# A change to a kernel

A Trainium2 kernel in raw Bass. Each change is traced through the code before it is run; then its result is given, and at the end why.

## The inputs

From the reference program:

~~~python
kernel_name = 'mk_adaln_d1_jaxref_r8_563a82'
_drawn_inputs = setup_inputs
def setup_inputs(seed: int=0):
    np.random.seed(seed)
    _w = jnp.asarray
    def _L0_attn_setup():
        import jax, jax.numpy as jnp
        import numpy as np
        D_HEAD = 64
        MASK_FILL = -1000000.0
        key = jax.random.key(seed)
        ks = jax.random.split(key, 5)
        batch, seq, d_model, n_heads, d_head = (4, 256, 128, 16, D_HEAD)
        bound_qkv = float(np.sqrt(6.0 / (d_model + n_heads * d_head)))
        bound_out = float(np.sqrt(6.0 / (d_head + n_heads * d_model)))
        return {'resid': jax.random.normal(ks[0], (batch, seq, d_model), dtype=jnp.float32), 'W_Q': jax.random.uniform(ks[1], (d_model, n_heads, d_head), jnp.float32, -bound_qkv, bound_qkv), 'W_K': jax.random.uniform(ks[2], (d_model, n_heads, d_head), jnp.float32, -bound_qkv, bound_qkv), 'W_V': jax.random.uniform(ks[3], (d_model, n_heads, d_head), jnp.float32, -bound_qkv, bound_qkv), 'W_out': jax.random.uniform(ks[4], (d_head, n_heads, d_model), jnp.float32, -bound_out, bound_out), 'b_out': jnp.zeros((d_model,), dtype=jnp.float32)}
    _L0_attn_in = _L0_attn_setup()
    def _L0_ffn_setup():
        import jax, jax.numpy as jnp
        import numpy as np
        from jax import lax
        D = 128
        H = 512
        E = 8
        TOPK = 2
        key = jax.random.key(seed)
        ks = jax.random.split(key, 7)
        s = 0.02
        return {'x': jax.random.normal(ks[0], (2, 256, D), dtype=jnp.float32), 'W1': jax.random.normal(ks[1], (E, D, H), dtype=jnp.float32) * s, 'b1': jnp.zeros((E, H), dtype=jnp.float32), 'W2': jax.random.normal(ks[2], (E, H, D), dtype=jnp.float32) * s, 'b2': jnp.zeros((E, D), dtype=jnp.float32), 'Wr': jax.random.normal(ks[3], (D, E), dtype=jnp.float32) * s, 'br': jnp.zeros((E,), dtype=jnp.float32)}
    _L0_ffn_in = _L0_ffn_setup()
    _L0_c = _w((lambda *s: np.random.randn(*s).astype(np.float32) * 0.05)(16, 128))
    _L0_wmod = _w((lambda *s: np.random.randn(*s).astype(np.float32) * 0.05)(128, 6 * 128) * 128 ** (-0.5))
    _d = {'L0_attn_resid': _L0_attn_in['resid'], 'L0_attn_W_Q': _L0_attn_in['W_Q'], 'L0_attn_W_K': _L0_attn_in['W_K'], 'L0_attn_W_V': _L0_attn_in['W_V'], 'L0_attn_W_out': _L0_attn_in['W_out'], 'L0_attn_b_out': _L0_attn_in['b_out'], 'L0_ffn_W1': _L0_ffn_in['W1'], 'L0_ffn_b1': _L0_ffn_in['b1'], 'L0_ffn_W2': _L0_ffn_in['W2'], 'L0_ffn_b2': _L0_ffn_in['b2'], 'L0_ffn_Wr': _L0_ffn_in['Wr'], 'L0_ffn_br': _L0_ffn_in['br'], 'L0_c': _L0_c, 'L0_wmod': _L0_wmod}
    _x0 = _d['L0_attn_resid']
    _d['L0_attn_resid'] = jax.random.normal(jax.random.fold_in(jax.random.key(seed), 1), (16, 512, 128), dtype=_x0.dtype)
    del _x0
    return _d
def setup_inputs(seed=0):
    import zlib
    import numpy as np
    out = dict(_drawn_inputs(seed))
    spreads = {'L0_attn_b_out': (0.0, 0.338),
     'L0_ffn_b1': (0.0, 0.8),
     'L0_ffn_b2': (0.0, 0.487),
     'L0_ffn_br': (0.0, 0.46)}
    factors = {'L0_attn_W_Q': 8.0,
     'L0_attn_W_K': 8.0,
     'L0_attn_W_V': 4.134,
     'L0_attn_W_out': 4.081,
     'L0_ffn_W1': 5.97,
     'L0_ffn_W2': 5.39,
     'L0_ffn_Wr': 3.655}
    for name, (base, spread) in spreads.items():
        noise = np.random.default_rng([zlib.crc32(name.encode()), seed]).standard_normal(out[name].shape)
        drawn = base * np.exp(spread * noise) if base else spread * noise
        out[name] = jnp.asarray(drawn.astype(out[name].dtype))
    for name, factor in factors.items():
        out[name] = (out[name] * factor).astype(out[name].dtype)
    return out
~~~

## The kernel

This version passes the check below. Parts that the changes do not touch are left out, as marked.

~~~python
from contextlib import ExitStack
import concourse.bass as bass
from concourse import mybir
F32 = mybir.dt.float32
F32R = mybir.dt.float32r
ALU = mybir.AluOpType
ACT = mybir.ActivationFunctionType
AX = mybir.AxisListType
ds = bass.ds
P = 128
EPS = 1e-5
NEG = -1e30
BIG = 3e38
GATE_MIN = 0.25
ROW_ORDER = [3, 2, 0, 1]
UNITS = [[3], [2, 0], [1]]
UNIT_END = [1, 3, 4]
ROW_AT = {3: 0, 2: 512, 0: 896, 1: 1024}
ROW_IN_BANK = {3: 0, 2: 0, 0: 384, 1: 0}
HEAD_COLS = 1280
V_CHUNKS = [[0, 1, 2], [3], [4], [5], [6], [7], [], []]
KEY_AT = {0: 0, 1: 512, 3: 896, 2: 1024}
def adaln_moe_kernel(nc, resid, W_Q, W_K, W_V, W_out, b_out, W1, b1, W2, b2, Wr, br, c_in, wmod, out):
    B, S, D = resid.shape
    NH, DH = W_Q.shape[1], W_Q.shape[2]
    E, _, H = W1.shape
    NT = S // P
    NP = NH // 2
    HC = H // P
    QK = NH * DH
    SCALE = float(DH) ** -0.5
    assert D == P and S == 512 and DH == 64 and NP == 8 and E == 8 and HC == 4 and B >= 3
    gates_dram = nc.dram_tensor("gates_dram", (B, 2 * D), F32, kind="Internal").ap()
    with ExitStack() as ctx:
        def sb(name, shape, dt=F32, at=ctx):
            return at.enter_context(nc.sbuf_tensor(name, shape, dt))
        def sem(name):
            return ctx.enter_context(nc.semaphore(name))
        banks = ctx.enter_context(nc.psum_tensor("banks", [P, 8, 512], F32))
        q_bank, k_bank = banks[:, 0, :], banks[:, 1, :]
        s_banks = [banks[:, 2 + i, :] for i in range(3)]
        t_banks = [banks[:, 5 + i, :] for i in range(2)]
        g_bank = banks[:, 7, :]
        x_all = sb("x_all", [P, B * NT, D])
        ident = sb("ident", [P, P])
        mod_cols = sb("mod_cols", [P, 6, B])
# ... lines 47 to 57 left out
        xn = sb("xn", [P, NT, D])
        hf = sb("hf", [P, S])
        def pair(per, b, p):
            return per * NP * b + per * p
        def wait_alone(engine, semaphore, count):
            engine.wait_ge(semaphore, count)
            engine.nop(nofuse=True)
        def batches(engine, body):
            body(0, True, False)
            with engine.Fori(1, B - 1) as b:
                body(b, False, False)
            body(B - 1, False, True)
        def before(b, p):
            return (b, p - 1) if p > 0 else (b - 1, NP - 1)
        def two_before(b, p):
            return before(*before(b, p))
        def after(b, p):
            return (b, p + 1) if p < NP - 1 else (b + 1, 0)
        x_in = sem("x_in")
        with ExitStack() as pa:
# ... lines 78 to 179 left out
                    def _(act):
                        act.wait_ge(cols_ok, 2)
                        act.activation(e_c, c_cols, ACT.Exp, scale=-1.0).then_inc(exp_c, 1)
# ... lines 183 to 214 left out
            z_ps = sem("z_ps")
            v_ps = sem("v_ps")
            lnT_ps = sem("lnT_ps")
            o_ps = sem("o_ps")
            q_hi = sem("q_hi")
            k_hi = sem("k_hi")
            t_act = sem("t_act")
            p_exp = sem("p_exp")
            v_done = sem("v_done")
            h_full = sem("h_full")
            q_lo = sem("q_lo")
            k_lo = sem("k_lo")
# ... lines 227 to 229 left out
            z_done = sem("z_done")
# ... lines 231 to 235 left out
            o_biased = sem("o_biased")
# ... lines 237 to 242 left out
            with nc.Block() as block:
                @block.sync
                def _(sp):
                    def dup(b, p):
                        for h in range(2):
                            src, dst = (0, DH) if h == 0 else (DH, 0)
                            sp.wait_ge(k_hi, pair(2, b, p) + h + 1)
                            sp.dma_start(k_hi2[dst:dst + DH, p % 2, h, :].bitcast(F32),
                                         k_hi2[src:src + DH, p % 2, h, :].bitcast(F32)).then_inc(k_dup[p % 2], 16)
                    def body(b, first, last):
                        if first:
                            dup(0, 0)
                        for p in range(NP):
                            if p == 0 and not last:
                                sp.wait_ge(x_in, 16 * b + 16)
                                sp.dma_start(x_all[:, ds((b + 1) * NT, NT), :],
                                             resid[ds(b + 1, 1)].rearrange("b (t p) d -> p (b t) d", p=P))\
                                    .then_inc(x_in, 16)
                            if not (last and p == NP - 1):
                                dup(*after(b, p))
                    batches(sp, body)
                @block.gpsimd
                def _(pool):
                    def inv_std(b):
                        wait_alone(pool, ln_mv, NT * b + NT)
                        pool.tensor_scalar(var_eps[:, :], meanvar[:, :, 1], EPS, 1.0, ALU.add, ALU.mult)\
                            .then_inc(ln_eps, 1)
                        pool.wait_ge(ln_eps, b + 1)
                        pool.tensor_tensor(rstd[:, :], var_eps[:, :], neg_half[:, :], ALU.pow).then_inc(ln_rstd, 1)
                    inv_std(0)
                    def body(b, first, last):
                        for p in range(NP):
                            if p == 4 and not last:
                                inv_std(b + 1)
                            for h in range(2):
                                wait_alone(pool, rden, pair(2, b, p) + h + 1)
                                for r in ROW_ORDER:
                                    at, n = ROW_AT[r], (r + 1) * P
                                    part = probs[:, p % 2, h, at:at + n]
                                    pool.tensor_scalar(part, part, rdenom[:, p % 2, 4 * h + r:4 * h + r + 1], 1.0,
                                                       ALU.mult, ALU.mult)\
                                        .then_inc(p_norm, 1)
                    batches(pool, body)
                @block.tensor
                def _(pe):
                    def split_product(ps, a, b):
                        pe.matmul(ps, a[0], b[0], start=True, stop=False)
                        pe.matmul(ps, a[1], b[0], start=False, stop=False)
                        return pe.matmul(ps, a[0], b[1], start=False, stop=True)
                    h_cols = (h_hi[:, :], h_lo[:, :])
                    def project(b, p, v_chunks):
                        pe.wait_ge(h_rest, b + 1)
                        if v_chunks is not None:
                            pe.wait_ge(v_done, v_chunks)
                        for w, bank, read in ((wq, q_bank, q_lo), (wk, k_bank, k_lo)):
                            if not isinstance(b, int) or b > 0 or p > 0:
                                pe.wait_ge(read, pair(2, b, p))
                            cols = slice(p * P, (p + 1) * P)
                            split_product(bank, (w[0][:, cols], w[1][:, cols]), h_cols).then_inc(qk_ps, 1)
                    def h_transposes(b):
                        pe.wait_ge(ln_xn, NT * b + NT)
                        for t in range(NT):
                            mm = pe.transpose(g_bank[:, t * P:(t + 1) * P], xn[:, t, :], ident[:, :])
                        mm.then_inc(lnT_ps, 1)
                    def scores(b, p, h, u, begin):
                        if h == 0 and u == 0:
                            pe.wait_ge(q_lo, pair(2, b, p) + 2)
                            pe.wait_ge(k_lo, pair(2, b, p) + 2)
                            pe.wait_ge(k_dup[p % 2], 128 * b + 32 * (p // 2) + 32)
                        if h == 1 or not begin:
                            pe.wait_ge(s_masked, pair(8, b, p) + 4 * (h - 1) + UNIT_END[u])
                        for r in UNITS[u]:
                            n = (r + 1) * P
                            at = ROW_IN_BANK[r]
                            ps = s_banks[u][:, at:at + n]
                            q = q_split[:, p % 2, h, r * P:(r + 1) * P]
                            pe.matmul(ps, q, k_hi2[:, p % 2, h, 0:n], start=True, stop=False)
                            mm = pe.matmul(ps, q, k_rest[:, p % 2, h, 0:n], start=False, stop=True)
                        mm.then_inc(s_ps, 1)
                    T_UNITS = [[(0, 0, r, r * P) for r in range(4)],
# ... lines 323 to 326 left out
                    def transposes(b, p, u, begin):
                        if u == 0:
                            pe.wait_ge(p_norm, pair(8, b, p) + 4)
                        if u == 2:
                            pe.wait_ge(p_norm, pair(8, b, p) + 8)
                        if u == 0 and not begin:
                            pe.wait_ge(t_act, pair(2, b, p))
                        if u == 1 and not begin:
                            pe.wait_ge(t_dve, pair(3, b, p))
                        if u == 2:
                            pe.wait_ge(t_dve, pair(3, b, p) + 1)
                        if u == 3:
                            pe.wait_ge(t_act, pair(2, b, p) + 1)
                        if u == 4:
                            pe.wait_ge(t_dve, pair(3, b, p) + 2)
                        bank = t_banks[(5 * p + u) % 2]
                        for h, c, r, at in T_UNITS[u]:
                            src = ROW_AT[r] + c * P
                            mm = pe.transpose(bank[:, at:at + P], probs[:, p % 2, h, src:src + P], ident[:, :])
                        mm.then_inc(t_ps, 1)
                    def weigh_values(b, p, g_free):
                        pe.wait_ge(t_dve, pair(3, b, p) + 3)
                        pe.wait_ge(t_act, pair(2, b, p) + 2)
                        pe.wait_ge(v_done, 8 * b + 4 + 4 * (p // 4))
                        pe.wait_ge(*g_free)
                        for c in range(NT):
                            for h in range(2):
                                n = S - c * P
                                hc = (2 * p + h) * DH
                                mm = pe.matmul(g_bank[h * DH:(h + 1) * DH, c * P:S], v_sb[:, c, hc:hc + DH],
                                               probs_T[:, h, KEY_AT[c]:KEY_AT[c] + n], start=(c == 0), stop=(c == NT - 1))
                        mm.then_inc(z_ps, 1)
                    def values(b, i):
                        t, half = i % 4, i // 4
                        if i > 0:
                            pe.wait_ge(v_done, 8 * b + i - 1)
                        toks, cols = slice(t * P, (t + 1) * P), slice(half * 512, half * 512 + 512)
                        split_product((q_bank, k_bank)[i % 2], (h_hi[:, toks], h_lo[:, toks]),
                                      (wv[0][:, cols], wv[1][:, cols])).then_inc(v_ps, 1)
                    def project_out(b):
                        pe.wait_ge(z_done, pair(1, b, NP))
                        for t in range(NT):
                            for p in range(NP):
                                mm = pe.matmul(g_bank[:, t * P:(t + 1) * P], z_T[:, p, t * P:(t + 1) * P], wo[:, p, :],
                                               start=(p == 0), stop=(p == NP - 1))
                        mm.then_inc(o_ps, 1)
                    def body(b, first, last):
                        if first:
                            h_transposes(0)
                            project(0, 0, None)
                        for p in range(NP):
                            begin = first and p == 0
                            prev, prev2 = before(b, p), two_before(b, p)
                            scores(b, p, 0, 0, begin)
                            if not (first and p < 2):
                                if first and p == 2:
                                    g_free = (h_full, 1)
                                elif p == 7 and not last:
                                    g_free = (h_full, b + 2)
                                elif p == 2:
                                    g_free = (o_biased, b)
                                else:
                                    g_free = (z_done, pair(1, *prev2))
                                weigh_values(*prev2, g_free)
                            scores(b, p, 0, 1, begin)
                            if not begin:
                                transposes(*prev, 0, first and p == 1)
                            scores(b, p, 0, 2, begin)
                            if not begin:
                                transposes(*prev, 1, first and p == 1)
                            if not (last and p == NP - 1):
                                project(*after(b, p), 8 * b + V_CHUNKS[p - 1][-1] + 1 if p > 0 and V_CHUNKS[p - 1] else None)
                            if p == 6 and not last:
                                pe.wait_ge(z_done, pair(1, b, p) - 1)
                                h_transposes(b + 1)
                            for u in range(3):
                                if not begin:
                                    transposes(*prev, 2 + u, False)
                                scores(b, p, 1, u, begin)
                            for i in V_CHUNKS[p]:
                                pe.wait_ge(q_lo, pair(2, b, p) + 4)
                                pe.wait_ge(k_lo, pair(2, b, p) + 4)
                                values(b, i)
                            if p == 1 and not first:
                                project_out(b - 1)
                    batches(pe, body)
                    end = B - 1
                    weigh_values(end, NP - 2, (z_done, pair(1, end, NP - 2)))
                    for u in range(5):
                        transposes(end, NP - 1, u, False)
                    weigh_values(end, NP - 1, (z_done, pair(1, end, NP - 1)))
                    project_out(end)
                @block.scalar
                def _(act):
                    def h_evac(b):
                        act.wait_ge(lnT_ps, b + 1)
                        if not isinstance(b, int) or b > 0:
                            act.wait_ge(h_rest, b)
                        act.activation(hf[:, :], g_bank, ACT.Identity, bias=mod_cols[:, 0, ds(b, 1)],
                                       scale=mod_cols[:, 1, ds(b, 1)]).then_inc(h_full, 1)
                    def round_qk(b, p, reused):
                        for n, (dst, bank, done) in enumerate(((q_split, q_bank, q_hi), (k_hi2, k_bank, k_hi))):
                            act.wait_ge(qk_ps, pair(2, b, p) + n + 1)
                            if reused and n == 0:
                                act.wait_ge(s_ps, pair(6, b, p) - 6)
                            for h in range(2):
                                half = slice(h * DH, (h + 1) * DH)
                                act.activation(dst[half, p % 2, h, :], bank[half, :], ACT.Copy).then_inc(done, 1)
                    def evac_T(b, p, u, begin):
                        act.wait_ge(t_ps, pair(5, b, p) + u + 1)
                        if not begin:
                            act.wait_ge(z_ps, pair(1, b, p))
                        act.activation(probs_T[:, u // 2, 512:1024], t_banks[(5 * p + u) % 2], ACT.Copy)\
                            .then_inc(t_act, 1)
                    def exponentials(b, p, h, rows):
                        for r in rows:
                            i = 4 * h + ROW_ORDER.index(r)
                            at, n, col = ROW_AT[r], (r + 1) * P, 4 * h + r
                            act.wait_ge(s_masked, pair(8, b, p) + i + 1)
                            part = probs[:, p % 2, h, at:at + n]
                            act.activation(part, part, ACT.Exp, bias=neg_max[:, p % 2, col:col + 1], scale=-1.0,
                                           accum_out=denom[:, p % 2, col:col + 1]).then_inc(p_exp, 1)
                    h_evac(0)
                    round_qk(0, 0, False)
                    def body(b, first, last):
                        for p in range(NP):
                            begin = first and p == 0
                            prev = before(b, p)
                            exponentials(b, p, 0, [3, 2, 0])
                            if not begin:
                                evac_T(*prev, 1, first and p == 1)
                            exponentials(b, p, 0, [1])
                            if not (last and p == NP - 1):
                                round_qk(*after(b, p), not begin)
                            if p == 6 and not last:
                                h_evac(b + 1)
                            if not begin:
                                evac_T(*prev, 3, False)
                            exponentials(b, p, 1, [3, 2, 0, 1])
                            for i in V_CHUNKS[p]:
                                act.wait_ge(v_ps, 8 * b + i + 1)
                                act.activation(v_sb[:, i % 4, (i // 4) * 512:(i // 4) * 512 + 512],
                                               (q_bank, k_bank)[i % 2], ACT.Copy).then_inc(v_done, 1)
                    batches(act, body)
                    evac_T(B - 1, NP - 1, 1, False)
                    evac_T(B - 1, NP - 1, 3, False)
                @block.vector
                def _(dve):
                    def ln_stats(b):
                        dve.wait_ge(x_in, 16 * b + 16)
                        for t in range(NT):
                            dve.bn_stats(stats[:, t, :], x_all[:, ds(b * NT + t, 1), :].rearrange("p a d -> p (a d)"))\
                                .then_inc(ln_stat, 1)
                        for t in range(NT):
                            wait_alone(dve, ln_stat, NT * b + t + 1)
                            dve.bn_aggr(meanvar[:, t, :], stats[:, t, :]).then_inc(ln_mv, 1)
                    def ln_apply(b):
                        dve.wait_ge(ln_rstd, b + 1)
                        if not isinstance(b, int) or b > 0:
                            dve.wait_ge(lnT_ps, b)
                        for t in range(NT):
                            dve.tensor_scalar(xn[:, t, :], x_all[:, ds(b * NT + t, 1), :].rearrange("p a d -> p (a d)"),
                                              meanvar[:, t, 0:1], rstd[:, t:t + 1], ALU.subtract, ALU.mult)\
                                .then_inc(ln_xn, 1)
                    def split_h(b):
                        dve.wait_ge(h_full, b + 1)
                        if not isinstance(b, int) or b > 0:
                            dve.wait_ge(qk_ps, pair(2, b, 0))
                        dve.tensor_copy(h_hi[:, :], hf[:, :]).then_inc(h_rounded, 1)
                        dve.wait_ge(h_rounded, b + 1)
                        dve.tensor_tensor(h_lo[:, :], hf[:, :], h_hi[:, :].bitcast(F32), ALU.subtract).then_inc(h_rest, 1)
                    def rest_qk(b, p):
                        for h in range(2):
                            own, other = slice(h * DH, (h + 1) * DH), slice((1 - h) * DH, (2 - h) * DH)
                            dve.wait_ge(q_hi, pair(2, b, p) + h + 1)
                            dve.tensor_tensor(q_split[other, p % 2, h, :], q_bank[own, :],
                                              q_split[own, p % 2, h, :].bitcast(F32), ALU.subtract).then_inc(q_lo, 1)
                        for h in range(2):
                            own = slice(h * DH, (h + 1) * DH)
                            dve.wait_ge(k_hi, pair(2, b, p) + h + 1)
                            dve.tensor_tensor(k_rest[own, p % 2, h, :], k_bank[own, :],
                                              k_hi2[own, p % 2, h, :].bitcast(F32), ALU.subtract).then_inc(k_lo, 1)
                    def evac_T(b, p, u, begin):
                        dve.wait_ge(t_ps, pair(5, b, p) + u + 1)
                        if not begin:
                            dve.wait_ge(z_ps, pair(1, b, p))
                        bank = t_banks[(5 * p + u) % 2]
                        if u < 4:
                            dst, src = probs_T[:, u // 2, 0:512], bank
                        else:
                            dst, src = probs_T[:, :, 1024:1280], bank.rearrange("p (h n) -> p h n", h=2)
                        dve.tensor_copy(dst, src).then_inc(t_dve, 1)
                    def mask_and_max(b, p, h, u, early):
                        if h == 0 and u == 0 and not early:
                            wait_alone(dve, t_ps, pair(5, b, p) - 5)
                        wait_alone(dve, s_ps, pair(6, b, p) + 3 * h + u + 1)
                        for r in UNITS[u]:
                            at, n, col = ROW_AT[r], (r + 1) * P, ROW_IN_BANK[r]
                            dve.tensor_tensor_reduce(out=probs[:, p % 2, h, at:at + n], in0=s_banks[u][:, col:col + n],
                                                     in1=mask_w[:, 512 - n:512], scale=-SCALE, scalar=BIG,
                                                     op0=ALU.add, op1=ALU.min,
                                                     accum_out=neg_max[:, p % 2, 4 * h + r:4 * h + r + 1])\
                                .then_inc(s_masked, 1)
                    def invert_sums(b, p, h):
                        dve.wait_ge(p_exp, pair(8, b, p) + 4 * h + 4)
                        dve.reciprocal(rdenom[:, p % 2, 4 * h:4 * h + 4], denom[:, p % 2, 4 * h:4 * h + 4])\
                            .then_inc(rden, 1)
                    def evac_z(b, p):
                        dve.wait_ge(z_ps, pair(1, b, p) + 1)
                        dve.tensor_copy(z_T[:, p, :], g_bank).then_inc(z_done, 1)
                    def add_bias(b):
                        dve.wait_ge(o_ps, b + 1)
                        dve.tensor_tensor(attn[:, :, :], g_bank.rearrange("p (t d) -> p t d", t=NT),
                                          bo_b[:, :].unsqueeze(1).broadcast_to([P, NT, D]), ALU.add).then_inc(o_biased, 1)
                    def add_attention(b):
                        dve.wait_ge(o_biased, b + 1)
                        dve.tensor_tensor(attn[:, :, :], attn[:, :, :],
                                          gate_a[:, ds(b, 1), :].broadcast_to([P, NT, D]), ALU.mult).then_inc(o_gated, 1)
                        dve.wait_ge(o_gated, b + 1)
                        xs = x_all[:, ds(b * NT, NT), :]
                        dve.tensor_tensor(xs, xs, attn[:, :, :], ALU.add).then_inc(x_mid, 1)
                    ln_stats(0)
                    ln_apply(0)
                    split_h(0)
                    rest_qk(0, 0)
                    def body(b, first, last):
                        for p in range(NP):
                            begin = first and p == 0
                            early = first and p < 2
                            prev, prev2 = before(b, p), two_before(b, p)
                            if p == 2 and not first:
                                add_bias(b - 1)
                            mask_and_max(b, p, 0, 0, early)
                            if not begin:
                                invert_sums(*prev, 1)
                            if not early:
                                evac_z(*prev2)
                            mask_and_max(b, p, 0, 1, early)
                            if not begin:
                                evac_T(*prev, 0, first and p == 1)
                            mask_and_max(b, p, 0, 2, early)
                            if not (last and p == NP - 1):
                                rest_qk(*after(b, p))
                            invert_sums(b, p, 0)
                            if p == 6 and not last:
                                split_h(b + 1)
                            if not begin:
                                evac_T(*prev, 2, False)
                            mask_and_max(b, p, 1, 0, early)
                            mask_and_max(b, p, 1, 1, early)
                            if not begin:
                                evac_T(*prev, 4, False)
                            mask_and_max(b, p, 1, 2, early)
                            if p == 2 and not first:
                                add_attention(b - 1)
                            if p == 3 and not last:
                                ln_stats(b + 1)
                            if p == 5 and not last:
                                ln_apply(b + 1)
                    batches(dve, body)
                    end = B - 1
                    invert_sums(end, NP - 1, 1)
                    evac_z(end, NP - 2)
                    for u in (0, 2, 4):
                        evac_T(end, NP - 1, u, False)
# ... lines 592 to 594 left out
        with ExitStack() as pb:
# ... lines 596 to 624 left out
            with nc.Block() as block:
                @block.sync
                def _(sp):
                    sp.dma_start(w1_raw, W1.rearrange("e d h -> d e h")).then_inc(load_w1, 16)
                    sp.dma_start(w2_sb[:, :, :, :], W2.rearrange("e (c p) d -> p e c d", p=P)).then_inc(load_w2, 16)
                    sp.wait_ge(load_w2, 16)
                @block.vector
                def _(dve):
                    CHAIN = 7 + NT
# ... lines 634 to 684 left out
                def _(pool):
                    with pool.Fori(0, B) as b:
                        wait_alone(pool, r_mv, NT * b + NT)
                        pool.tensor_scalar(var_eps[:, :], meanvar[:, :, 1], EPS, 1.0, ALU.add, ALU.mult).then_inc(r_eps, 1)
                        pool.wait_ge(r_eps, b + 1)
                        pool.tensor_tensor(rstd[:, :], var_eps[:, :], neg_half[:, :], ALU.pow).then_inc(r_rstd, 1)
                @block.scalar
                def _(act):
                    with act.Fori(0, B) as b:
                        act.wait_ge(r_T_ps, b + 1)
                        act.activation(hf[:, :], banks[:, 0, :], ACT.Identity, bias=mod_cols[:, 3, ds(b, 1)],
                                       scale=mod_cols[:, 4, ds(b, 1)]).then_inc(r_full, 1)
                        act.wait_ge(r_shift, b + 1)
                        act.activation(expd[:, :, :], shifted[:, :, :], ACT.Exp).then_inc(r_exp, 1)
# ... lines 699 to 744 left out
                    def body(b, first, last):
                        for e in range(E):
                            first_layer(b, e, first and e == 0)
                            if e > 0:
                                second_layer(b, e - 1, first and e < 3)
                        second_layer(b, E - 1, False)
                    batches(pe, body)
                @block.scalar
                def _(act):
                    def body(b, first, last):
                        for e in range(E):
                            if not (first and e < 2):
                                act.wait_ge(y_ps, E * b + e - 1)
                            for c in range(HC):
                                act.wait_ge(hid_ps, HC * (E * b + e) + c + 1)
                                act.activation(hidden[:, e % 2, c, :], banks[:, c, :], ACT.Gelu,
                                               bias=b1_cols[:, e * HC + c:e * HC + c + 1]).then_inc(hid, 1)
                    batches(act, body)
                @block.vector
                def _(dve):
                    def body(b, first, last):
                        if not first:
                            dve.wait_ge(y_out, b)
                        for e in range(E):
                            dve.wait_ge(y_ps, E * b + e + 1)
                            for t in range(NT):
                                y = banks[:, 4 + e % 2, t * P:(t + 1) * P]
                                w = wts[:, ds(b * NT + t, 1), e:e + 1].rearrange("p a e -> p (a e)")
                                if e == 0:
                                    dve.tensor_scalar(acc[:, t, :], y, w, None, ALU.mult).then_inc(y_acc, 1)
                                else:
                                    dve.wait_ge(y_acc, NT * (E * b + e - 1) + t + 1)
                                    dve.scalar_tensor_tensor(out=acc[:, t, :], in0=y, scalar=w, in1=acc[:, t, :],
                                                             op0=ALU.mult, op1=ALU.add).then_inc(y_acc, 1)
                        dve.wait_ge(y_acc, NT * E * b + NT * E)
                        dve.tensor_tensor(acc[:, :, :], acc[:, :, :],
                                          gate_b[:, ds(b, 1), :].broadcast_to([P, NT, D]), ALU.mult).then_inc(y_gated, 1)
                        dve.wait_ge(y_gated, b + 1)
                        if not first:
                            dve.wait_ge(stored, 16 * b)
                        dve.tensor_tensor(y_result[:, :, :], acc[:, :, :], x_all[:, ds(b * NT, NT), :], ALU.add)\
                            .then_inc(y_out, 1)
                    batches(dve, body)
                @block.sync
                def _(sp):
                    def body(b, first, last):
                        sp.wait_ge(y_out, b + 1)
                        sp.dma_start(out[ds(b, 1)].rearrange("b (t p) d -> p (b t) d", p=P), y_result[:, :, :])\
                            .then_inc(stored, 16)
                    batches(sp, body)
                    sp.wait_ge(stored, 16 * B)
_INS = ["L0_attn_resid", "L0_attn_W_Q", "L0_attn_W_K", "L0_attn_W_V", "L0_attn_W_out", "L0_attn_b_out",
        "L0_ffn_W1", "L0_ffn_b1", "L0_ffn_W2", "L0_ffn_b2", "L0_ffn_Wr", "L0_ffn_br", "L0_c", "L0_wmod"]
def kernel(**inputs):
# ... lines 799 to 804 left out
    for name in _INS:
        a = _np.ascontiguousarray(inputs[name])
        arrays[f"in_{name}_dram"] = a
        args.append(nc.dram_tensor(f"in_{name}_dram", a.shape, _mybir.dt.from_np(a.dtype), kind="ExternalInput").ap())
    shape = inputs["L0_attn_resid"].shape
    args.append(nc.dram_tensor("out_0_dram", shape, _mybir.dt.from_np(_np.dtype("float32")), kind="ExternalOutput").ap())
# ... lines 811 to 814 left out
~~~

## The check

Each version is built for the chip and then run in the instruction-level simulator with its race detector on. The run must end, and the outputs must be finite and agree with the reference within bounds. A version can fail by a data race, a semaphore race, a deadlock, NaN or inf, wrong values, a read of memory that it has not written, or a refusal by the build. The simulator fills memory that was never written with NaN and refuses most reads of bytes that still belong to an earlier tile.

## Change 1, to the kernel above

~~~diff
--- before.py
+++ after.py
@@ -18,7 +18,7 @@
 ROW_AT = {3: 0, 2: 512, 0: 896, 1: 1024}
 ROW_IN_BANK = {3: 0, 2: 0, 0: 384, 1: 0}
 HEAD_COLS = 1280
-V_CHUNKS = [[0, 1, 2], [3], [4], [5], [6], [7], [], []]
+V_CHUNKS = [[0, 1], [2, 3], [4], [5], [6], [7], [], []]
 KEY_AT = {0: 0, 1: 512, 3: 896, 2: 1024}
 def adaln_moe_kernel(nc, resid, W_Q, W_K, W_V, W_out, b_out, W1, b1, W2, b2, Wr, br, c_in, wmod, out):
     B, S, D = resid.shape
@@ -71,6 +71,8 @@
             return (b, p - 1) if p > 0 else (b - 1, NP - 1)
         def two_before(b, p):
             return before(*before(b, p))
+        def three_before(b, p):
+            return before(*two_before(b, p))
         def after(b, p):
             return (b, p + 1) if p < NP - 1 else (b + 1, 0)
         x_in = sem("x_in")
@@ -272,7 +274,7 @@
                     inv_std(0)
                     def body(b, first, last):
                         for p in range(NP):
-                            if p == 4 and not last:
+                            if p == 5 and not last:
                                 inv_std(b + 1)
                             for h in range(2):
                                 wait_alone(pool, rden, pair(2, b, p) + h + 1)
@@ -290,10 +292,10 @@
                         pe.matmul(ps, a[1], b[0], start=False, stop=False)
                         return pe.matmul(ps, a[0], b[1], start=False, stop=True)
                     h_cols = (h_hi[:, :], h_lo[:, :])
-                    def project(b, p, v_chunks):
+                    def project(b, p, banks_free):
                         pe.wait_ge(h_rest, b + 1)
-                        if v_chunks is not None:
-                            pe.wait_ge(v_done, v_chunks)
+                        if banks_free is not None:
+                            pe.wait_ge(*banks_free)
                         for w, bank, read in ((wq, q_bank, q_lo), (wk, k_bank, k_lo)):
                             if not isinstance(b, int) or b > 0 or p > 0:
                                 pe.wait_ge(read, pair(2, b, p))
@@ -302,7 +304,7 @@
                     def h_transposes(b):
                         pe.wait_ge(ln_xn, NT * b + NT)
                         for t in range(NT):
-                            mm = pe.transpose(g_bank[:, t * P:(t + 1) * P], xn[:, t, :], ident[:, :])
+                            mm = pe.transpose(q_bank[:, t * P:(t + 1) * P], xn[:, t, :], ident[:, :])
                         mm.then_inc(lnT_ps, 1)
                     def scores(b, p, h, u, begin):
                         if h == 0 and u == 0:
@@ -344,11 +346,12 @@
                             src = ROW_AT[r] + c * P
                             mm = pe.transpose(bank[:, at:at + P], probs[:, p % 2, h, src:src + P], ident[:, :])
                         mm.then_inc(t_ps, 1)
-                    def weigh_values(b, p, g_free):
+                    def weigh_values(b, p):
                         pe.wait_ge(t_dve, pair(3, b, p) + 3)
                         pe.wait_ge(t_act, pair(2, b, p) + 2)
                         pe.wait_ge(v_done, 8 * b + 4 + 4 * (p // 4))
-                        pe.wait_ge(*g_free)
+                        if not isinstance(b, int) or b > 0 or p > 0:
+                            pe.wait_ge(z_done, pair(1, b, p))
                         for c in range(NT):
                             for h in range(2):
                                 n = S - c * P
@@ -356,20 +359,23 @@
                                 mm = pe.matmul(g_bank[h * DH:(h + 1) * DH, c * P:S], v_sb[:, c, hc:hc + DH],
                                                probs_T[:, h, KEY_AT[c]:KEY_AT[c] + n], start=(c == 0), stop=(c == NT - 1))
                         mm.then_inc(z_ps, 1)
-                    def values(b, i):
+                    def values(b, p, i):
                         t, half = i % 4, i // 4
+                        pe.wait_ge((q_lo, k_lo)[i % 2], pair(2, b, p) + 4)
                         if i > 0:
                             pe.wait_ge(v_done, 8 * b + i - 1)
                         toks, cols = slice(t * P, (t + 1) * P), slice(half * 512, half * 512 + 512)
                         split_product((q_bank, k_bank)[i % 2], (h_hi[:, toks], h_lo[:, toks]),
                                       (wv[0][:, cols], wv[1][:, cols])).then_inc(v_ps, 1)
-                    def project_out(b):
-                        pe.wait_ge(z_done, pair(1, b, NP))
-                        for t in range(NT):
-                            for p in range(NP):
-                                mm = pe.matmul(g_bank[:, t * P:(t + 1) * P], z_T[:, p, t * P:(t + 1) * P], wo[:, p, :],
-                                               start=(p == 0), stop=(p == NP - 1))
-                        mm.then_inc(o_ps, 1)
+                    def project_out(b, t, k_taken):
+                        if t == 0:
+                            pe.wait_ge(z_done, pair(1, b, NP))
+                            pe.wait_ge(k_lo, k_taken)
+                        for p in range(NP):
+                            mm = pe.matmul(k_bank[:, t * P:(t + 1) * P], z_T[:, p, t * P:(t + 1) * P], wo[:, p, :],
+                                           start=(p == 0), stop=(p == NP - 1))
+                        if t == NT - 1:
+                            mm.then_inc(o_ps, 1)
                     def body(b, first, last):
                         if first:
                             h_transposes(0)
@@ -378,51 +384,57 @@
                             begin = first and p == 0
                             prev, prev2 = before(b, p), two_before(b, p)
                             scores(b, p, 0, 0, begin)
+                            if not (last and p == NP - 1):
+                                if p > 0 and V_CHUNKS[p - 1]:
+                                    banks_free = (v_done, 8 * b + V_CHUNKS[p - 1][-1] + 1)
+                                else:
+                                    banks_free = None
+                                if p == 3 and not first:
+                                    pe.wait_ge(o_biased, b)
+                                project(*after(b, p), banks_free)
+                            scores(b, p, 0, 1, begin)
+                            scores(b, p, 0, 2, begin)
                             if not (first and p < 2):
-                                if first and p == 2:
-                                    g_free = (h_full, 1)
-                                elif p == 7 and not last:
-                                    g_free = (h_full, b + 2)
-                                elif p == 2:
-                                    g_free = (o_biased, b)
-                                else:
-                                    g_free = (z_done, pair(1, *prev2))
-                                weigh_values(*prev2, g_free)
-                            scores(b, p, 0, 1, begin)
+                                weigh_values(*prev2)
+                            out_tiles = list(range(NT)) if p == 2 and not first else []
                             if not begin:
                                 transposes(*prev, 0, first and p == 1)
-                            scores(b, p, 0, 2, begin)
-                            if not begin:
                                 transposes(*prev, 1, first and p == 1)
-                            if not (last and p == NP - 1):
-                                project(*after(b, p), 8 * b + V_CHUNKS[p - 1][-1] + 1 if p > 0 and V_CHUNKS[p - 1] else None)
+                            scores(b, p, 1, 0, begin)
+                            if not begin:
+                                transposes(*prev, 2, False)
+                            for i in V_CHUNKS[p]:
+                                values(b, p, i)
                             if p == 6 and not last:
-                                pe.wait_ge(z_done, pair(1, b, p) - 1)
+                                pe.wait_ge(q_lo, pair(2, b, p) + 4)
                                 h_transposes(b + 1)
-                            for u in range(3):
-                                if not begin:
-                                    transposes(*prev, 2 + u, False)
-                                scores(b, p, 1, u, begin)
-                            for i in V_CHUNKS[p]:
-                                pe.wait_ge(q_lo, pair(2, b, p) + 4)
-                                pe.wait_ge(k_lo, pair(2, b, p) + 4)
-                                values(b, i)
-                            if p == 1 and not first:
-                                project_out(b - 1)
+                            if out_tiles:
+                                project_out(b - 1, out_tiles.pop(0), pair(2, b, p) + 4)
+                            scores(b, p, 1, 1, begin)
+                            if not begin:
+                                transposes(*prev, 3, False)
+                            if out_tiles:
+                                project_out(b - 1, out_tiles.pop(0), pair(2, b, p) + 4)
+                            scores(b, p, 1, 2, begin)
+                            if not begin:
+                                transposes(*prev, 4, False)
+                            for t in out_tiles:
+                                project_out(b - 1, t, None)
+                    end = B - 1
                     batches(pe, body)
-                    end = B - 1
-                    weigh_values(end, NP - 2, (z_done, pair(1, end, NP - 2)))
+                    weigh_values(end, NP - 2)
                     for u in range(5):
                         transposes(end, NP - 1, u, False)
-                    weigh_values(end, NP - 1, (z_done, pair(1, end, NP - 1)))
-                    project_out(end)
+                    weigh_values(end, NP - 1)
+                    for t in range(NT):
+                        project_out(end, t, pair(2, end, NP))
                 @block.scalar
                 def _(act):
                     def h_evac(b):
                         act.wait_ge(lnT_ps, b + 1)
                         if not isinstance(b, int) or b > 0:
                             act.wait_ge(h_rest, b)
-                        act.activation(hf[:, :], g_bank, ACT.Identity, bias=mod_cols[:, 0, ds(b, 1)],
+                        act.activation(hf[:, :], q_bank, ACT.Identity, bias=mod_cols[:, 0, ds(b, 1)],
                                        scale=mod_cols[:, 1, ds(b, 1)]).then_inc(h_full, 1)
                     def round_qk(b, p, reused):
                         for n, (dst, bank, done) in enumerate(((q_split, q_bank, q_hi), (k_hi2, k_bank, k_hi))):
@@ -452,21 +464,22 @@
                         for p in range(NP):
                             begin = first and p == 0
                             prev = before(b, p)
-                            exponentials(b, p, 0, [3, 2, 0])
-                            if not begin:
-                                evac_T(*prev, 1, first and p == 1)
-                            exponentials(b, p, 0, [1])
                             if not (last and p == NP - 1):
                                 round_qk(*after(b, p), not begin)
-                            if p == 6 and not last:
-                                h_evac(b + 1)
-                            if not begin:
-                                evac_T(*prev, 3, False)
-                            exponentials(b, p, 1, [3, 2, 0, 1])
+                            exponentials(b, p, 0, ROW_ORDER)
+                            if not begin:
+                                evac_T(*prev, 1, first and p == 1)
+                            exponentials(b, p, 1, [3])
                             for i in V_CHUNKS[p]:
                                 act.wait_ge(v_ps, 8 * b + i + 1)
                                 act.activation(v_sb[:, i % 4, (i // 4) * 512:(i // 4) * 512 + 512],
                                                (q_bank, k_bank)[i % 2], ACT.Copy).then_inc(v_done, 1)
+                            if p == 6 and not last:
+                                h_evac(b + 1)
+                            exponentials(b, p, 1, [2, 0])
+                            if not begin:
+                                evac_T(*prev, 3, False)
+                            exponentials(b, p, 1, [1])
                     batches(act, body)
                     evac_T(B - 1, NP - 1, 1, False)
                     evac_T(B - 1, NP - 1, 3, False)
@@ -495,17 +508,16 @@
                         dve.tensor_copy(h_hi[:, :], hf[:, :]).then_inc(h_rounded, 1)
                         dve.wait_ge(h_rounded, b + 1)
                         dve.tensor_tensor(h_lo[:, :], hf[:, :], h_hi[:, :].bitcast(F32), ALU.subtract).then_inc(h_rest, 1)
-                    def rest_qk(b, p):
-                        for h in range(2):
-                            own, other = slice(h * DH, (h + 1) * DH), slice((1 - h) * DH, (2 - h) * DH)
-                            dve.wait_ge(q_hi, pair(2, b, p) + h + 1)
-                            dve.tensor_tensor(q_split[other, p % 2, h, :], q_bank[own, :],
-                                              q_split[own, p % 2, h, :].bitcast(F32), ALU.subtract).then_inc(q_lo, 1)
-                        for h in range(2):
-                            own = slice(h * DH, (h + 1) * DH)
-                            dve.wait_ge(k_hi, pair(2, b, p) + h + 1)
-                            dve.tensor_tensor(k_rest[own, p % 2, h, :], k_bank[own, :],
-                                              k_hi2[own, p % 2, h, :].bitcast(F32), ALU.subtract).then_inc(k_lo, 1)
+                    def rest_q(b, p, h):
+                        own, other = slice(h * DH, (h + 1) * DH), slice((1 - h) * DH, (2 - h) * DH)
+                        dve.wait_ge(q_hi, pair(2, b, p) + h + 1)
+                        dve.tensor_tensor(q_split[other, p % 2, h, :], q_bank[own, :],
+                                          q_split[own, p % 2, h, :].bitcast(F32), ALU.subtract).then_inc(q_lo, 1)
+                    def rest_k(b, p, h):
+                        own = slice(h * DH, (h + 1) * DH)
+                        dve.wait_ge(k_hi, pair(2, b, p) + h + 1)
+                        dve.tensor_tensor(k_rest[own, p % 2, h, :], k_bank[own, :],
+                                          k_hi2[own, p % 2, h, :].bitcast(F32), ALU.subtract).then_inc(k_lo, 1)
                     def evac_T(b, p, u, begin):
                         dve.wait_ge(t_ps, pair(5, b, p) + u + 1)
                         if not begin:
@@ -536,7 +548,7 @@
                         dve.tensor_copy(z_T[:, p, :], g_bank).then_inc(z_done, 1)
                     def add_bias(b):
                         dve.wait_ge(o_ps, b + 1)
-                        dve.tensor_tensor(attn[:, :, :], g_bank.rearrange("p (t d) -> p t d", t=NT),
+                        dve.tensor_tensor(attn[:, :, :], k_bank.rearrange("p (t d) -> p t d", t=NT),
                                           bo_b[:, :].unsqueeze(1).broadcast_to([P, NT, D]), ALU.add).then_inc(o_biased, 1)
                     def add_attention(b):
                         dve.wait_ge(o_biased, b + 1)
@@ -548,43 +560,54 @@
                     ln_stats(0)
                     ln_apply(0)
                     split_h(0)
-                    rest_qk(0, 0)
+                    for h in range(2):
+                        rest_q(0, 0, h)
+                    for h in range(2):
+                        rest_k(0, 0, h)
                     def body(b, first, last):
                         for p in range(NP):
                             begin = first and p == 0
                             early = first and p < 2
-                            prev, prev2 = before(b, p), two_before(b, p)
-                            if p == 2 and not first:
+                            prev = before(b, p)
+                            has_next = not (last and p == NP - 1)
+                            if p == 3 and not first:
                                 add_bias(b - 1)
+                            if not (first and p < 3):
+                                evac_z(*three_before(b, p))
+                            if not begin:
+                                invert_sums(*prev, 1)
                             mask_and_max(b, p, 0, 0, early)
-                            if not begin:
-                                invert_sums(*prev, 1)
-                            if not early:
-                                evac_z(*prev2)
+                            if has_next:
+                                rest_q(*after(b, p), 0)
                             mask_and_max(b, p, 0, 1, early)
+                            if has_next:
+                                rest_q(*after(b, p), 1)
+                            mask_and_max(b, p, 0, 2, early)
+                            if has_next:
+                                rest_k(*after(b, p), 0)
                             if not begin:
                                 evac_T(*prev, 0, first and p == 1)
-                            mask_and_max(b, p, 0, 2, early)
-                            if not (last and p == NP - 1):
-                                rest_qk(*after(b, p))
+                            if has_next:
+                                rest_k(*after(b, p), 1)
+                            mask_and_max(b, p, 1, 0, early)
                             invert_sums(b, p, 0)
+                            if not begin:
+                                evac_T(*prev, 2, False)
                             if p == 6 and not last:
                                 split_h(b + 1)
-                            if not begin:
-                                evac_T(*prev, 2, False)
-                            mask_and_max(b, p, 1, 0, early)
                             mask_and_max(b, p, 1, 1, early)
+                            mask_and_max(b, p, 1, 2, early)
                             if not begin:
                                 evac_T(*prev, 4, False)
-                            mask_and_max(b, p, 1, 2, early)
-                            if p == 2 and not first:
+                            if p == 3 and not first:
                                 add_attention(b - 1)
-                            if p == 3 and not last:
+                            if p == 4 and not last:
                                 ln_stats(b + 1)
                             if p == 5 and not last:
                                 ln_apply(b + 1)
                     batches(dve, body)
                     end = B - 1
+                    evac_z(end, NP - 3)
                     invert_sums(end, NP - 1, 1)
                     evac_z(end, NP - 2)
                     for u in (0, 2, 4):
~~~

### Trace

1. Hunks in order.
   - `V_CHUNKS` becomes `[[0, 1], [2, 3], [4], [5], [6], [7], [], []]`.
   - `three_before` is added.
   - Pool's `inv_std(b + 1)` moves to p=5.
   - `project` takes a (semaphore, count) pair.
   - `h_transposes` and `h_evac` move from `g_bank` to `q_bank`.
   - `weigh_values` loses `g_free` and waits on `z_done`.
   - `values` waits on only its own bank's `q_lo` or `k_lo`.
   - `project_out` goes to `k_bank`, one tile per call, at p=2; `add_bias` reads `k_bank` at p=3.
   - PE, ACT and DVE bodies are reordered. `rest_qk` splits into `rest_q`/`rest_k`, and `evac_z` lags by three.

2. `g_bank` users. In this block only `weigh_values` writes it and `evac_z` reads it now. Does the wait match? At p the call is for prev2, index n-2, waiting `z_done >= n-2`, which means evac_z of index n-3. DVE runs `evac_z(*three_before(b, p))` near the head of iteration p. For b=0, p=2 the target is (0,0): no wait, and nothing in this block used the bank before. For b=1, p=0: three_before=(0,5), prev2=(0,6), count 6. evac_z(0,5) waits `z_ps` 6, given by weigh_values(0,5) in PE iteration (0,7). Counts agree.

3. `q_bank` holding the normalised transposes. First trip: `h_transposes(0)`, then `project(0, 0, None)` waits `h_rest` 1, reached only through split_h, `h_full` and h_evac(0)'s read. At p=6 the guard is `pe.wait_ge(q_lo, pair(2, b, p) + 4)`: in batch 0 that is 16, all of rest_q through pair 7. Each rest_q waited for `q_hi`, so ACT's reads are done too. V chunk 6, the last in `q_bank`, was written at p=4, and project at p=5 waited `v_done` 8b+7. The next writer, project(b+1,0) at p=7, has `banks_free` None. Is anything missing? It waits `h_rest` b+2, which follows h_evac(b+1). That wait closes it.

4. `h_hi` overwritten by split_h(b+1) at p=6: its wait `qk_ps >= pair(2, b+1, 0)` = 16(b+1) needs project(b,7), issued at PE p=6. Chunk 7's matmuls at p=5 are earlier, and matmuls complete in program order as the Trainium skill's TensorE page states. `hf` reuse still has `act.wait_ge(h_rest, b)`.

5. V chunks. p=0: chunk 0 into `q_bank` after `q_lo` 16b+4 (rest_q of pair 1); chunk 1 into `k_bank` after `k_lo` 16b+4. p=1: project waits `v_done` 8b+2; chunk 2 waits 8b+1, chunk 3 waits 8b+2. p=2: project waits 8b+4. p=5: chunk 7. project at p=6 waits 8b+8. First use: weigh_values(b,0) at p=2 needs 8b+4, chunks 0 to 3, all issued by p=1. weigh_values(b,4) at p=6 needs 8b+8. Overwrites of `v_sb`: chunk 4 touches columns 512 and up, last read by weigh_values(b-1,7) at p=1, before PE reaches chunk 4 at p=2. The `v_ps` wait orders ACT.

6. `k_bank` for the output projection. At p=2 the first tile waits `z_done` 8b and `k_lo` 16b+8, that is rest_k of pair 3, which project wrote at the head of p=2. Chunk 3 was freed by `v_done` 8b+4. Chunk 4 at p=2 uses `q_bank`, so no other matmul touches `k_bank` between the four tiles. Each tile's start clears written-bits over the bank, but earlier tiles are complete groups and data stays. Next writer: project at p=3, after `pe.wait_ge(o_biased, b)`. DVE's add_bias(b-1) stands first in its p=3 and waits `o_ps` b, which PE gives at the end of p=2. No cycle.

7. Does `z_T` get overwritten early? evac_z(b-1,7) runs at DVE p=2, so `z_done` reaches 8b. weigh_values(b-1,7) was at PE p=1. evac_z(b,0) runs at p=3 after add_bias's `o_ps` wait, thus after every tile was read. `out_tiles` pops 0 and 1, then 2 and 3 with `None`, unused because t is not 0.

8. Deadlock walk, iteration p.
   - PE: S00, project(p+1), S01, S02, weigh(p-2), T0, T1, S10, T2, values, S11, T3, S12, T4.
   - ACT: round_qk(p+1) needs project and `s_ps` 6n, all of pair p-1. Then head 0, evac_T 1, one row of head 1, V, h_evac, the rest.
   - DVE: mask 00, rest_q, masks, rest_k, evac_T 0, rest_k, mask 10.
   
   rest_q needs only ACT's opening step. T0 needs `p_norm` of prev head 0, and T2 needs head 1 through invert_sums(prev,1), now ahead of mask 00 and fed by ACT's p-1 tail. T2 also needs evac_T 0, which waits T0 and weigh(p-2). T3 needs ACT evac_T 1; T4 needs DVE evac_T 2. Values need rest_k half 1, after evac_T 0 only. At p=6 DVE's split_h precedes mask 11, but h_transposes precedes S11 and ACT's h_evac follows only row 3 of head 1, from mask 10. No wait points backwards.

9. Layer norm. ln_stats(b+1) at DVE p=4, pool's inv_std at its p=5 head after (4,1), whose `rden` comes from DVE's p=5 head; ln_apply ends p=5; PE uses xn at p=6. Consistent, and `xn` reuse keeps `lnT_ps`.

10. Split reads. rest_q half 0 may run while ACT rounds half 1 of the same bank: partitions 0–63 against 64–127, different quadrants, which the PSUM page of the Trainium skill says do not collide. `q_split` and `k_rest` slots p%2 are protected by ACT's `s_ps` wait before `q_hi`/`k_hi`. Moving invert_sums: `rdenom` of pair p-1 was last read for pair p-3, whose transposes mask(p-1) had waited for through `t_ps`; `denom` of pair p is written only after mask(p), ordered the same way.

11. Tail. DVE runs evac_z 5, invert_sums 7, evac_z 6, then evac_T. PE's weigh_values(end,6) waits `z_done` for index 5, now added. project_out waits `k_lo` 16B, exactly the total of rest_k increments. The last DVE lines are left out; they would hold evac_z(end,7) and add_bias, whose source is changed inside the function.

12. Operands: DVE reads one PSUM input, ACT reads PSUM, PE writes fp32 into one bank. Each semaphore keeps its one producing engine. The riskiest new access is project_out in `k_bank`, closed by `k_lo` 16b+8 before and `o_biased` b after. No fault was found; the forecast is that the version passes.

Verdict before the run: it passes the check (chance of passing: 88 in 100).

### Result

The version passed the check.

## Why change 1 passed

A near version failed with a data race:

~~~text
RaceCondition: Single-core race (core 0)
WRITE(z_T) without proper synchronization with prior op READ(z_T) which is PE instruction #594, but this WRITE is only synchronized with PE instructions through #593.
Prior Instruction I-1652 :  PE Matmult out=[dt.float32@banks_set+768:[[4096, 128], [1, 128]]] in=[dt.float32@wo_set:[[1024, 128], [1, 128]], dt.float32@z_T_set+256:[[4096, 128], [1, 128]]] start_tensor_calc=True stop_tensor_calc=False tile_size=(128, 128) tile_position=(0, 0) 
Current Instruction I-4594 : DVE TensorCopy wait:S[z_ps]>=R[DVE_tmp_4557] out=[dt.float32@z_T_set:[[4096, 128], [1, 512]]] in=[dt.float32@banks_set+3584:[[4096, 128], [1, 512]]]  update:S[z_done]++1
~~~

From that version to this one (the hunks that bear on the fault; 3 others are left out):

~~~diff
--- before.py
+++ after.py
@@ -571,10 +571,10 @@
                             prev = before(b, p)
                             has_next = not (last and p == NP - 1)
+                            if p == 3 and not first:
+                                add_bias(b - 1)
                             if not (first and p < 3):
                                 evac_z(*three_before(b, p))
                             if not begin:
                                 invert_sums(*prev, 1)
-                            if p == 3 and not first:
-                                add_bias(b - 1)
                             mask_and_max(b, p, 0, 0, early)
                             if has_next:
~~~

The easiest place to break is slot 0 of `z_T`. Output tiles of batch b-1 are now multiplied during p=2, tiles 2 and 3 last, after `transposes(*prev, 4, False)`. At p=3 DVE's lagged `evac_z(*three_before(b, p))` writes `z_T[:, 0, :]` for (b, 0).

Its own `z_ps` wait covers only `weigh_values(b, 0)`, issued before those tiles. What orders it is `add_bias(b - 1)` ahead of it in DVE's stream: `dve.wait_ge(o_ps, b + 1)`, called with b-1, waits for `o_ps` b, which PE gives on the last matmul of tile 3.

The near version ran `evac_z` first. By then DVE had waited on PE only up to the `t_ps` of the last transposes, which fits "through #593". The unprotected read, #594, is `z_T_set+256` with `start_tensor_calc=True`: slot 0, columns 256 on, so tile 2, p=0, the first matmul after them. The write is a DVE TensorCopy to `z_T_set` that waits on `z_ps`: slot 0 of `evac_z`. Message and code name the same pair.

The deciding rule comes from the code and the message: a write is ordered after a PE read only by a wait that the completion of this read, of a later matmul in PE's order, or of an explicit PE drain behind the read, feeds.

The trace in hindsight. The forecast was right. Step 7 decided it: "evac_z(b,0) runs at p=3 after add_bias's `o_ps` wait" is exactly the order that the near version lacked. The recounts in steps 2 to 6 and 9 to 11 agree with the code, including `z_done` 6 at b=1, p=0, `k_lo` 16b+8 for the first tile and 16B for the tail. Step 11 partly rested on the left-out last DVE lines; the passing run settles that doubt for the simulator, as it does the deadlock walk in step 8. Step 12 named `k_bank` as riskiest, while the near failure was on `z_T`. Behaviour on a chip was not run.

To carry over. When a consumer is split into pieces and moved later on one engine, check that each overwrite of its input waits for the last piece; the overwriter's own data wait may be met before that piece runs.
